# A change to a kernel

A Trainium2 kernel in raw Bass. Each change is traced through the code before it is run; then its result is given, and at the end why.

## The inputs

From the reference program:

~~~python
kernel_name = 'mk_seq_postln_d2_jaxref_r4_8a5948'
~~~

The reference program's inputs, by name, type and shape:

~~~text
L0_attn_x: float32 [4, 1024, 256]
L0_attn_Wq: float32 [256, 256]
L0_attn_Wk: float32 [256, 256]
L0_attn_Wv: float32 [256, 512]
L0_attn_Wg: float32 [256, 512]
L0_attn_Wgk1: float32 [256, 16]
L0_attn_Wgk2: float32 [16, 256]
L0_attn_bgk2: float32 [256]
L0_attn_Wo: float32 [512, 256]
L0_attn_rms_w: float32 [128]
L0_ffn_ln_gamma: float32 [256]
L0_ffn_ln_beta: float32 [256]
L0_ffn_router_w: float32 [8, 256]
L0_ffn_gate_up_w: float32 [8, 1536, 256]
L0_ffn_down_w: float32 [8, 256, 768]
L0_ffn_shared_gate_up_w: float32 [512, 256]
L0_ffn_shared_down_w: float32 [256, 256]
L1_attn_Wq: float32 [512, 256]
L1_attn_bq: float32 [512]
L1_attn_Wk: float32 [512, 256]
L1_attn_bk: float32 [512]
L1_attn_Wv: float32 [256, 256]
L1_attn_bv: float32 [256]
L1_attn_Wo: float32 [256, 256]
L1_attn_bo: float32 [256]
L1_attn_head_norm_w: float32 [16, 16]
L1_attn_lq1: float32 [16, 16]
L1_attn_lk1: float32 [16, 16]
L1_attn_lq2: float32 [16, 16]
L1_attn_lk2: float32 [16, 16]
L1_ffn_Wr: float32 [256, 8]
L1_ffn_Wi: float32 [8, 256, 256]
L1_ffn_Wo: float32 [8, 256, 256]
~~~

## The kernel

This version passes the check below. Parts that the changes do not touch are left out, as marked.

~~~python
from collections import namedtuple
from contextlib import ExitStack
import numpy as np
import concourse.bass as bass
from concourse import mybir
F32 = mybir.dt.float32
BF16 = mybir.dt.bfloat16
F32R = mybir.dt.float32r
I32 = mybir.dt.int32
U32 = mybir.dt.uint32
NT = 71
ALU = mybir.AluOpType
ACT = mybir.ActivationFunctionType
AX = mybir.AxisListType.X
HALF = (0, 1)
# ... lines 16 to 18 left out
        self.sem, self.n = sem, 0
    def on(self, ins):
        ins.then_inc(self.sem, 1)
        self.n += 1
        return self.n
# ... lines 24 to 34 left out
def mm3(e, o, lh, ll, rh, rl, start, stop):
    e.matmul(o, lh, rh, start=start, stop=False)
    e.matmul(o, lh, rl, start=False, stop=False)
    return e.matmul(o, ll, rh, start=False, stop=stop)
# ... lines 39 to 43 left out
        first = n if i == 0 else first
# ... lines 45 to 51 left out
    return e.activation(dst, tmp, ACT.Exp, scale=-0.5)
def layernorm_apply(e, K, tiles, outs):
    return [e.tensor_scalar(o, t, K.MV[:, i, 0:1], K.RS[:, i:i + 1], ALU.subtract, ALU.mult)
# ... lines 55 to 60 stand in the diff
    S = GLA(K.banks[0])
    sb = lambda n, s, d=F32: ctx.enter_context(nc.sbuf_tensor(n, s, d))
# ... lines 63 to 72 left out
    GAM, BET, RW = sb("GAM", [128, 256]), sb("BET", [128, 256]), sb("RW", [128, 2, 8])
# ... lines 74 to 78 left out
    GA, GE, GG = sb("GA", [128, 1024]), sb("GE", [128, 1024]), sb("GG", [128, 1024])
# ... lines 80 to 84 left out
    AT = sb("AT", [128, 16, 128])
    SG = sb("SG", [128, 4, 512])
# ... lines 87 to 92 stand in the diff
    xt_ld, xs_ld, xs_st = (S.g_xt0, S.g_xt1), (S.g_xs0, S.g_xs1), (S.g_st0, S.g_st1)
    nth = lambda t: 16 * (t // 2 + 1)
    ctx.close()
    turned = [list(range(8))]
    for t in range(8):
        turned.append([turned[-1][r] for r in (2, 5, 6, 3, 4, 1, 7, 0)])
    def sp(e):
# ... lines 100 to 105 left out
        for d, n in ((TRI, "c_tri"), (MSK, "c_msk"), (RMS, "rms"), (WO, "wo0")):
            e.dma_start(d[:], A[n]).then_inc(S.g_ld_tri, 16)
        e.dma_start(XTS[1][:].rearrange("p k b s -> p (k b) s"), A["xt"][1]).then_inc(S.g_xt1, 16)
        for t in HALF:
# ... lines 110 to 120 stand in the diff
                e.dma_start(x_out[:, :, u, :], XS[u % 2][:]).then_inc(xs_st[u % 2], 16)
# ... lines 122 to 127 left out
    def pool(e):
        for d, z in ((XG, 1.0), (QG, 0.0), (KZ, 0.0), (AT, 0.0), (ST8, 0.0)):
            e.memset(d[:], z).then_inc(S.g_cleared, 1)
        for t in range(9):
# ... lines 132 to 146 left out
            if t > 0:
# ... lines 148 to 151 left out
                e.wait_ge(own.pool.sem, n)
                e.tensor_tensor(nav[:, :, u, :], nav[:, :, u, :], BET[:].unsqueeze(1).to_broadcast([128, 4, 256]), ALU.add).then_inc(S.nr, 1)
# ... lines 154 to 159 stand in the diff
            if t == 0:
                e.wait_ge(S.g_xt0, 16)
                e.activation(XTH[:], XTS[0][:], ACT.Copy).then_inc(S.xhi, 1)
# ... lines 163 to 198 left out
            if t < 8:
                for h in HALF:
# ... lines 201 to 205 left out
                    e.activation(EP[:, h, :], PS[:, kb, :], ACT.Exp).then_inc(S.ep, 1)
# ... lines 207 to 212 stand in the diff
                        e.wait_ge(S.pe_kz, 2 * t + p + 1)
# ... lines 214 to 223 left out
            if t < 8:
# ... lines 225 to 230 left out
                if t < 7:
                    e.wait_ge(xt_ld[(t + 1) % 2], nth(t + 1))
                    e.wait_ge(S.pe_g, 4 * t + 4)
                    e.activation(XTH[:], XTS[(t + 1) % 2][:], ACT.Copy).then_inc(S.xhi, 1)
            if t > 0:
# ... lines 236 to 241 stand in the diff
                        if t > 0:
                            e.wait_ge(S.yy, 4 * t)
                        if b + hd:
                            e.wait_ge(own.act.sem, n)
                        n = own.act.on(e.activation(SQ[:], PS[:, bank[(3, 4, 7, 0)[b]], 128 * hd:128 * hd + 128], ACT.Square, accum_out=SS[:, 4 * b + hd:4 * b + hd + 1]))
# ... lines 247 to 253 stand in the diff
            xu = [XS[u % 2][:, b, :] for b in QUAD]
# ... lines 255 to 294 left out
            if t < 8:
                for h in HALF:
                    for p in HALF:
                        i = 2 * h + p
                        dst = AT[:].rearrange("p (b g) s -> p b g s", b=4)[:, 2 * p:2 * p + 2, 2 * h:2 * h + 2, :]
# ... lines 300 to 305 left out
                        for j in HALF:
# ... lines 307 to 312 stand in the diff
                    n = own.dve.on(a)
                e.wait_ge(own.dve.sem, n)
# ... lines 315 to 327 left out
            if t < 8:
                for c in HALF:
                    if c == 1 and t > 0:
                        turn_out()
                    for h in HALF:
                        for b in QUAD:
# ... lines 334 to 338 left out
                            else:
# ... lines 340 to 345 stand in the diff
                        e.wait_ge(S.sr, t + 1)
# ... lines 347 to 526 left out
    def done(e):
        e.wait_ge(S.lg, 8)
        e.wait_ge(S.nr, 8)
# ... lines 530 to 535 stand in the diff
        self.e, self.step, self.n = e, step, 0
    def wait(self):
        if self.n:
            self.e.wait_ge(self.step.sem, self.n)
    def put(self, ins):
        self.n = self.step.on(ins)
        return self.n
    def tt(self, o, x, y, op):
        self.wait()
        return self.put(self.e.tensor_tensor(o, x, y, op))
# ... lines 546 to 566 left out
    v.put(v.e.scalar_tensor_tensor(out=C.PB[:], in0=C.OH[:], scalar=-2.0, in1=C.PB[:], op0=ALU.mult, op1=ALU.add))
    top(C.M2, C.LG, C.R1)
def choice(sb, tag):
    t = [sb(n + tag, [128, 32, 8]) for n in ("LG", "PB", "OH", "T8")] + [sb(n + tag, [128, 32]) for n in ("M1", "M2", "R1")]
# ... lines 571 to 577 stand in the diff
    sb = lambda n, s, d=F32: ctx.enter_context(nc.sbuf_tensor(n, s, d))
    NALL = K.NALL
# ... lines 580 to 594 stand in the diff
    C = choice(sb, "a")
    t8 = lambda m: m.rearrange("p (t e) -> p t e", e=8)
# ... lines 597 to 603 stand in the diff
# ... lines 604 to 612 left out
    def sp(e):
        leave(e, K, before)
        for d, n in ((SLT, "c_slt"), (CNT, "c_cnt")):
# ... lines 616 to 623 stand in the diff
        residual(1)
        expert(0)
        expert(1)
# ... lines 627 to 635 stand in the diff
                e.wait_ge(xr_st[t % 2], nth(t))
                residual(t + 2)
            for x in {0: (2,), 1: (3, 4), 4: (5,), 5: (6,)}.get(t, ()):
                if x == 5:
                    e.wait_ge(S.pe_idx, 1)
# ... lines 641 to 647 stand in the diff
    def pool(e):
        leave(e, K, before)
        e.memset(ONE[:], 1.0).then_inc(S.m_one, 1)
# ... lines 651 to 658 left out
    def act(e):
        leave(e, K, before)
        def turned(t):
            for k in HALF:
                e.wait_ge(S.pe_snt, 2 * t + k + 1)
                if t > 0:
                    e.wait_ge(S.pe_sup, 4 * t)
                e.activation(SNT[:, k, :], PS[:, k, :], ACT.Copy).then_inc(S.snt, 1)
        def hidden(t):
            for n, f in enumerate((1, 0)):
                e.wait_ge(S.pe_sup, 4 * t + 2 * n + 1)
                if 2 * t + n:
                    e.wait_ge(S.shs, 2 * t + n)
                e.activation(SU, PS[:, 2 + 2 * f, :], ACT.Silu).then_inc(S.ssu, 1)
# ... lines 673 to 677 left out
        e.wait_ge(S.lgs, 1)
# ... lines 679 to 684 stand in the diff
        for t in range(1, 7):
            turned(t + 1)
# ... lines 687 to 692 stand in the diff
                e.wait_ge(S.pe_ht, s)
                if s > 1:
                    e.wait_ge(S.pe_dn, s - 1)
                e.activation(HB[:, 768:1536], PS[:, b0:b0 + 2, :].rearrange("p k s -> p (k s)")[:, 0:768], ACT.Copy).then_inc(S.ht, 1)
            if s < NT:
                gu = PS[:, 3 * (s % 2):3 * (s % 2) + 3, :].rearrange("p k s -> p (k s)")
# ... lines 699 to 705 stand in the diff
        def hidden(t):
            for n, f in enumerate((1, 0)):
                e.wait_ge(S.pe_sup, 4 * t + 2 * n + 2)
                e.wait_ge(S.ssu, 2 * t + n + 1)
                if t > 0:
                    e.wait_ge(S.pe_sdn, 2 * t)
                e.tensor_tensor(SHS[:, f, :], PS[:, 3 + 2 * f, :], SU, ALU.mult).then_inc(S.shs, 1)
        def added(t):
            for p in HALF:
                e.wait_ge(S.pe_sdn, 2 * t + p + 1)
                e.wait_ge(xr_ld[t % 2], nth(t))
                e.tensor_tensor(XR[t % 2][:, 2 * p:2 * p + 2, :], XR[t % 2][:, 2 * p:2 * p + 2, :],
                                PS[:, 2 + p, :].rearrange("p (b d) -> p b d", b=2), ALU.add).then_inc(S.sxa, 1)
        v.red(C.M1[:], K.LGA[:], ALU.max)
        v.wait()
        e.tensor_tensor(C.LG[:], K.LGA[:], UP8(C.M1[:]), ALU.subtract).then_inc(S.lgs, 1)
        e.wait_ge(S.probs, 1)
        choose_after(v, K, C)
# ... lines 724 to 729 stand in the diff
# ... lines 730 to 747 left out
        v.put(e.scalar_tensor_tensor(out=POS, in0=BT[:].unsqueeze(1).to_broadcast([128, 32, 8]), scalar=128.0, in1=POS, op0=ALU.mult, op1=ALU.add))
# ... lines 749 to 768 left out
        def index():
# ... lines 770 to 773 left out
            e.wait_ge(S.half, 2)
            e.tensor_copy(IDX[:], IDH[:]).then_inc(S.idx, 1)
        def experts():
# ... lines 777 to 785 stand in the diff
            v.wait()
            v.put(e.reciprocal(GT[0][:], GT[1][:]))
# ... lines 788 to 802 left out
        added(4)
        experts()
# ... lines 805 to 818 stand in the diff
                gu = PS[:, 3 * (s % 2):3 * (s % 2) + 3, :].rearrange("p k s -> p (k s)")
                e.wait_ge(S.si, s + 1)
                if s > 0:
# ... lines 822 to 828 stand in the diff
                e.wait_ge(S.pe_dn, s)
                if s > 2:
                    e.wait_ge(y_st[(s - 1) % 2], nth(s - 3))
                e.tensor_copy(YI[(s - 1) % 2][:], PS[:, 3 * ((s - 1) % 2) + 2, 0:256]).then_inc(S.yo, 1)
    def pe(e):
# ... lines 834 to 839 stand in the diff
                    e.wait_ge(S.snt, 2 * t - 1 + k)
# ... lines 841 to 865 left out
        def number_rows():
            e.wait_ge(S.hots, 2)
            for i in range(64):
                k, t = i // 32, i % 32
# ... lines 870 to 875 stand in the diff
        e.wait_ge(S.chosen, 1)
# ... lines 877 to 890 left out
# ... lines 891 to 914 stand in the diff
                for i in range(6):
                    a = e.transpose(PS[:, b1 + i // 4, 128 * (i % 4):128 * (i % 4) + 128], HI[:, 128 * i:128 * i + 128], idn[:])
                a.then_inc(S.pe_ht, 1)
# ... lines 918 to 926 stand in the diff
                e.wait_ge(S.ht, s)
# ... lines 928 to 941 left out
F16 = mybir.dt.float16
# ... lines 943 to 954 left out
def rope(nc, A, K, PS, D, own, before):
    ctx = ExitStack()
    S = ROPE(K.banks[0])
    sb = lambda n, s, d=F32: ctx.enter_context(nc.sbuf_tensor(n, s, d))
    X, GT, PI = K.X, K.GT, K.PI
# ... lines 960 to 973 left out
    MW, MB, RW, BD, CQ = (sb(n, [128, 2]) for n in ("MW", "MB", "RTW", "BD", "CQ"))
# ... lines 975 to 982 left out
    place = lambda i: (i // 8, i // 2 % 2, i % 2, i // 4 % 2)
# ... lines 984 to 1054 left out
        def high(i):
            e.wait_ge(S.r_sum, 2 * i + 2)
            if i >= NP:
                e.wait_ge(pp_st[i % NP], 16 * (i // NP))
            e.activation(PP[i % NP][:, 0, :, :], TT[i % NP][:, 0:2, :], ACT.Copy).then_inc(S.r_hi, 1)
# ... lines 1060 to 1121 left out
        def low(i):
            e.wait_ge(S.r_hi, i + 1)
            e.tensor_tensor(PP[i % NP][:, 1, :, :], TT[i % NP][:, 0:2, :], PP[i % NP][:, 0, :, :], ALU.subtract).then_inc(S.r_lo, 1)
# ... lines 1125 to 1243 left out
    return namedtuple("Stage", "pe dve act pool sp done")(pe, dve, act, pool, sp, done)
# ... lines 1245 to 1251 stand in the diff
    S = ATT(K.banks[1])
    s4 = lambda n, s, d=F32: keep.enter_context(nc.sbuf_tensor(n, s, d))
    sb = lambda n, s, d=F32: ctx.enter_context(nc.sbuf_tensor(n, s, d))
    X = K.X
    NE = 4
# ... lines 1257 to 1262 left out
    OT = s4("OT", [128, 1024])
    OA = [s4(f"OA{i}", [128, 8, 256]) for i in range(2)]
    OB = s4("OB", [128, 8, 256])
# ... lines 1266 to 1268 left out
    MS, ML = s4("MS", [128, 128]), s4("ML", [128, 128])
    QS = [sb(f"QS{i}", [128, 2, 1024], F16) for i in range(4)]
    KS = [sb(f"KS{i}", [128, 2, 1024], F16) for i in range(4)]
    VP = [sb(f"VP{i}", [128, 8, 288]) for i in range(2)]
    E = sb("E", [128, NE, 4, 512])
# ... lines 1274 to 1278 left out
    qk_ld = (S.a_qk0, S.a_qk1, S.a_qk2, S.a_qk3)
# ... lines 1280 to 1292 stand in the diff
    order = []
    def turn(key, sem, value):
        n = len(order)
        turns[key] = (2 * (n % 2), order[n - 2] if n > 1 else None)
        order.append((sem, value))
    for w in range(-2, 32):
        for s in range(24):
            if w + 2 < 32 and s in unit_of:
# ... lines 1301 to 1307 stand in the diff
                if s == 9:
# ... lines 1309 to 1320 left out
    pairs_free = order[-2:]
    pv = lambda k: PS[:, k:k + 2, :]
    flat2 = lambda k: pv(k).rearrange("p k s -> p (k s)")
    singles = (4, 5, 6)
    def span(m):
        p, kt = blocks[m % 12]
        q0 = max(128 * kt, 512 * p)
# ... lines 1328 to 1370 left out
    def pool(e):
# ... lines 1372 to 1409 left out
        for w in range(32):
            for s in range(24):
                m = 12 * w + s // 2
                p, kt, q0, n = span(m)
# ... lines 1414 to 1420 stand in the diff
                    add_heads(w - 1)
# ... lines 1422 to 1444 left out
    def act(e):
# ... lines 1446 to 1454 left out
        def put_rows(v):
# ... lines 1456 to 1462 left out
            e.activation(MT[:], PS[0:32, kb, 0:128], ACT.Copy, scale=-1.0 / MAXUNIT).then_inc(S.mhi, 1)
        for w in range(-2, 32):
            for s in range(24):
# ... lines 1466 to 1487 stand in the diff
                if w >= 8 and w % 8 == 0 and s == 23:
# ... lines 1489 to 1495 left out
            if w < 0:
# ... lines 1497 to 1509 stand in the diff
        if v > 1:
# ... lines 1511 to 1523 left out
        kb, _ = turns["out", b, q]
# ... lines 1525 to 1622 left out
    def pe(e):
        before.done(e)
        def products(m, half):
            w = m // 12
            b, g = w // 8, w % 8
            p, kt, q0, n = span(m)
            if half == 0:
                if kt == 0:
                    if p == 1:
                        e.wait_ge(S.ot0, w + 1)
                    elif w > 0:
                        e.wait_ge(S.ot1, w)
# ... lines 1635 to 1644 stand in the diff
                a = e.matmul(PS[32 * jj:32 * jj + 32, 7, 512 - n + c0:512 - n + c1], VP[b % 2][:, kt, 17 * hd:17 * hd + 32],
                             E[:, m % NE, jj, c0:c1], start=kt == 0 and half == 0, stop=True, skip_group_check=True)
            if c1 == n:
                a.then_inc(S.pe_av, 1)
        def maximum(v, s):
            parts = units[unit_of[s]]
# ... lines 1651 to 1655 left out
# ... lines 1656 to 1662 stand in the diff
                    e.matmul(PS[:, kb + x, 0:n * len(parts)].rearrange("p (z s) -> p z s", s=n)[:, :, n - 128:n], IDB[:],
# ... lines 1664 to 1675 left out
        for w in range(-2, 32):
            for s in range(24):
                if w + 2 < 32 and s in unit_of:
                    maximum(w + 2, s)
# ... lines 1680 to 1701 stand in the diff
                    if s == 9:
                        pe_join(e, b)
                    if s in (12, 17):
# ... lines 1705 to 1716 stand in the diff
def mix(nc, A, K, PS, D, own, out, at, keep):
    S = MIX(K.banks[2])
    T = at.S
    X, OA, OB = K.X, at.OA, at.OB
    sb = lambda n, s, d=F32: keep.enter_context(nc.sbuf_tensor(n, s, d))
# ... lines 1722 to 1734 left out
    kinds = []
# ... lines 1736 to 1738 left out
    for i, (what, n, k) in enumerate(kinds):
        freed = (S.tx, 2 * n + k + 1) if what == "x" else (S.clo, n + 1)
        uses[what, n, k] = (4 + i % 3, i)
        kinds[i] = freed
# ... lines 1743 to 1749 stand in the diff
        for x in range(8):
            e.dma_start(WI[:, x], A["wi"][x]).then_inc(S.x_ld_w, 16)
# ... lines 1752 to 1758 left out
        def turned(n, k):
            bank, _ = uses["x", n, k]
            xf = XF[n % 2]
            c = slice(512 * n, 512 * n + 512)
            e.wait_ge(S.pe_tx, 2 * n + k + 1)
            if k == 0:
                if n > 1:
                    e.wait_ge(S.pe_lg2, n - 1)
                    e.wait_ge(S.zlo, n - 1)
                else:
                    e.wait_ge(T.pe_pj, 6)
            e.activation(xf[:, k, :], PS[:, bank, :], ACT.Copy).then_inc(S.tx, 1)
            if k == 1:
                e.wait_ge(S.tx, 2 * n + 2)
                e.activation(ZH[:, :, c], xf, ACT.Copy).then_inc(S.zhi, 1)
# ... lines 1774 to 1798 left out
        def turned(n):
            c = slice(512 * n, 512 * n + 512)
            e.wait_ge(S.zhi, n + 1)
            e.tensor_tensor(ZL[:, :, c], XF[n % 2], ZH[:, :, c].bitcast(F32), ALU.subtract).then_inc(S.zlo, 1)
# ... lines 1803 to 1869 left out
        def turned(n, k):
            bank, _ = uses["x", n, k]
            e.wait_ge(*free_of(("x", n, k)))
            e.wait_ge(T.xd, n + 1)
            for i in QUAD:
                a = e.transpose(PS[:, bank, 128 * i:128 * i + 128], X[:, 4 * n + i, 128 * k:128 * k + 128], idn[:])
            a.then_inc(S.pe_tx, 1)
# ... lines 1877 to 1925 left out
def program(nc, A, out):
    with ExitStack() as ctx:
        PS = ctx.enter_context(nc.psum_tensor("PS", [128, 8, 512], F32))
        sb = lambda n, s, d=F32, c=ctx: c.enter_context(nc.sbuf_tensor(n, s, d))
        small = dict(IDN=sb("IDN", [128, 128]), EPS=sb("EPS", [128, 4]), ST=sb("ST", [128, 4, 6]), MV=sb("MV", [128, 4, 2]),
                     LV=sb("LV", [128, 4]), RS=sb("RS", [128, 4]), IREV=sb("IREV", [128, 8]), SCL=sb("SCL", [128, 1]),
# ... lines 1932 to 1944 stand in the diff
        st_gla = gla(nc, A, K, PS, D, own)
        st_moe = moe(nc, A, K, PS, D, own, st_gla)
        first.close()
        K = K._replace(X=sb("X", [128, 32, 256]))
        st_rope = rope(nc, A, K, PS, D, own, st_moe)
        late = ExitStack()
        st_att, parts = attention(nc, A, K, PS, D, own, st_rope, late)
# ... lines 1952 to 1975 left out
def layout(inputs):
# ... lines 1977 to 1992 left out
# ... lines 1993 to 2006 stand in the diff
# ... lines 2007 to 2016 left out
    row = np.arange(128) // 2 % 8
# ... lines 2018 to 2040 left out
~~~

## The check

Each version is built for the chip and then run in the instruction-level simulator with its race detector on. The run must end, and the outputs must be finite and agree with the reference within bounds. A version can fail by a data race, a semaphore race, a deadlock, NaN or inf, wrong values, a read of memory that it has not written, or a refusal by the build. The simulator fills memory that was never written with NaN and refuses most reads of bytes that still belong to an earlier tile.

## Change 1, to the kernel above

~~~diff
--- before.py
+++ after.py
@@ -55,6 +55,7 @@
             for i, (t, o) in enumerate(zip(tiles, outs))]
 GLA = group("""g_ld_first g_ld_w g_ld_tri g_ld_out g_xt0 g_xt1 g_xs0 g_xs1 g_st0 g_st1 g_nst g_cleared
     pe_x1 pe_qk pe_g2 pe_v pe_yt pe_tri pe_wo pe_at pe_kz pe_g pe_ob pe_sk pe_o pe_nt pe_lg
+    g_ws g_wst wphi wplo
     xhi xlo whi wlo xg ga gg vv yt ep em qg kd kg at kz sga sg ss sr yy xa mv1 rs1 mv2 rs2 n2 nr ntt lg""")
 def gla(nc, A, K, PS, D, own):
     ctx = ExitStack()
@@ -87,6 +88,7 @@
     Y, YT = sb("Y", [128, 4, 512]), sb("YT", [128, 16, 128])
     ST8 = sb("S", [128, 2, 2, 4, 128])
     SQ = sb("SQ", [128, 128])
+    WIN, WPH, WPL = sb("WIN", [128, 1536]), sb("WPH", [128, 1536], F16), sb("WPL", [128, 1536], F16)
     SS, SL, SR = sb("SS", [128, 16]), sb("SL", [128, 16]), sb("SR", [128, 16])
     raw = {n: (Y if n in "qv" else YT)[:].rearrange("p a b -> p (a b)")[:, c:c + 2 * w].rearrange("p (k w) -> p k w", k=2)
            for n, c, w in (("q", 0, 256), ("k", 0, 256), ("v", 1024, 512), ("g", 1024, 512))}
@@ -110,11 +112,27 @@
             e.dma_start(XS[t][:], x_in[:, :, t, :]).then_inc(xs_ld[t], 16)
         for d, n in ((GAM, "gam"), (BET, "bet"), (RW, "rw")):
             e.dma_start(d[:], A[n]).then_inc(S.g_ld_out, 16)
+        def weights(c):
+            if c > 0:
+                e.wait_ge(S.wplo, c)
+            e.dma_start(WIN[:], A["we"][c // 2][:, 1536 * (c % 2):1536 * (c % 2) + 1536]).then_inc(S.g_ws, 16)
+        def pairs(c):
+            e.wait_ge(S.wplo, c + 1)
+            for d, o in ((WPH, 0), (WPL, 3072)):
+                e.dma_start(D.WP[c // 2][:, o + 1536 * (c % 2):o + 1536 * (c % 2) + 1536], d[:]).then_inc(S.g_wst, 16)
+        weights(0)
         for t in range(9):
+            if t > 0:
+                pairs(2 * t - 1)
+                if t < 8:
+                    weights(2 * t)
             if t < 6:
                 e.wait_ge(S.xlo, t + 1)
                 e.wait_ge(S.pe_x1, t + 1)
                 e.dma_start(XTS[t % 2][:].rearrange("p k b s -> p (k b) s"), A["xt"][t + 2]).then_inc(xt_ld[t % 2], 16)
+            if t < 8:
+                pairs(2 * t)
+                weights(2 * t + 1)
             if t > 0:
                 u = t - 1
                 e.wait_ge(S.mv2, u + 1)
@@ -154,6 +172,17 @@
     def act(e):
         def explog():
             e.preload_act_table_set("natural_log_exp_and_others")
+        def high(c):
+            e.wait_ge(S.g_ws, 16 * (c + 1))
+            if c > 0:
+                e.wait_ge(S.g_wst, 32 * c)
+            n = own.act.on(e.activation(WPH[:], WIN[:], ACT.Square, accum_out=K.WSS[:, c:c + 1]))
+            e.wait_ge(own.act.sem, n)
+            n = own.act.on(e.activation(K.WSC[:, c:c + 1], K.WSS[:, c:c + 1], ACT.Ln, bias=K.EPS[:, 3:4], scale=2.0 ** -30))
+            e.wait_ge(own.act.sem, n)
+            n = own.act.on(e.activation(K.WSC[:, c:c + 1], K.WSC[:, c:c + 1], ACT.Exp, scale=-0.5))
+            e.wait_ge(own.act.sem, n)
+            e.activation(WPH[:], WIN[:], ACT.Copy, scale=K.WSC[:, c:c + 1]).then_inc(S.wphi, 1)
         for t in range(9):
             u = t - 1
             bank = turned[t]
@@ -207,6 +236,7 @@
                     if t > 0:
                         e.wait_ge(S.kd, 2 * t)
                     e.activation(EM[:, h, :], PS[:, kb, :], ACT.Exp, scale=-1.0).then_inc(S.em, 1)
+                high(2 * t)
                 for p in HALF:
                     for c in HALF:
                         r = slice(64 * c, 64 * c + 64)
@@ -236,6 +266,12 @@
                 e.wait_ge(S.mv2, u + 1)
                 rsqrt(e, own.act, K, K.RS[:, 0:4], K.MV[:, 0:4, 1], K.LV[:, 0:4], 1.0, 0).then_inc(S.rs2, 1)
             if t < 8:
+                high(2 * t + 1)
+                if t == 0:
+                    e.wait_ge(S.g_ld_out, 48)
+                    for i, d in enumerate((GAM, BET)):
+                        n = own.act.on(e.activation(GE[:, 256 * i:256 * i + 256], d[:], ACT.Square, accum_out=K.GBN[:, i:i + 1]))
+                    e.wait_ge(own.act.sem, n)
                 for b in QUAD:
                     for hd in QUAD:
                         e.wait_ge(S.pe_o, 8 * t + 4 + b + 1)
@@ -247,7 +283,11 @@
                 e.wait_ge(own.act.sem, n)
                 rsqrt(e, own.act, K, SR[:], SS[:], SL[:], 1.0 / 128, 0).then_inc(S.sr, 1)
     def dve(e):
-        ln_free = [0]
+        def low(c):
+            e.wait_ge(S.wphi, c + 1)
+            if c > 0:
+                e.wait_ge(S.g_wst, 32 * c)
+            e.scalar_tensor_tensor(out=WPL[:], in0=WIN[:], scalar=K.WSC[:, c:c + 1], in1=WPH[:], op0=ALU.mult, op1=ALU.subtract).then_inc(S.wplo, 1)
         for t in range(9):
             u = t - 1
             bank = turned[t]
@@ -307,6 +347,8 @@
                             a = e.copy_predicated(dst[:, j], MSK[:].unsqueeze(1).to_broadcast([128, 2, 128]),
                                                   PS[:, bank[1 + i], 256 * j:256 * j + 256].rearrange("p (h s) -> p h s", h=2))
                         a.then_inc(S.at, 1)
+            if t < 8:
+                low(2 * t)
             if t > 0:
                 e.wait_ge(S.rs1, u + 1)
                 for a in layernorm_apply(e, K, xu, xu):
@@ -340,6 +382,7 @@
                                 e.wait_ge(S.g_cleared, 5)
                             e.scalar_tensor_tensor(out=ST8[:, 1 - c, h, b, :], in0=ST8[:, c, h, b, :], scalar=ecol,
                                                    in1=PS[:, bank[5 + h], 128 * b:128 * b + 128], op0=ALU.mult, op1=ALU.add).then_inc(S.ss, 1)
+                low(2 * t + 1)
                 for b in QUAD:
                     for hd in QUAD:
                         c = slice(128 * hd, 128 * hd + 128)
@@ -530,6 +573,7 @@
         e.wait_ge(S.g_st0, 64)
         e.wait_ge(S.g_st1, 64)
         e.wait_ge(S.g_nst, 128)
+        e.wait_ge(S.g_wst, 512)
     return namedtuple("Stage", "pe dve act pool sp done")(pe, dve, act, pool, sp, done)
 class Vector:
     def __init__(self, e, step):
@@ -571,7 +615,7 @@
     return namedtuple("Choice", "LG PB OH T8 M1 M2 R1")(*t)
 MOE = group("""m_ld_cnt m_ld_shared m_ld_we m_xr0 m_xr1 m_st0 m_st1 m_one m_y0 m_y1
     pe_snt pe_sup pe_sdn pe_cnt pe_xt pe_up0 pe_up pe_ht pe_dn
-    snt ssu shs sxa lgs probs chosen gap gexp pos place te row hot wgt hots pe_idx half idx xit si hh ht yo""")
+    snt ssu shs sxa lgs probs chosen gap gexp pos place te row hot pe_ss qs qr un gsc xsc xih wgt hots pe_idx half idx xit si hh ht yo""")
 def moe(nc, A, K, PS, D, own, before):
     ctx = ExitStack()
     S = MOE(K.banks[1])
@@ -580,15 +624,18 @@
     nav = NALL[:].rearrange("p (b t) d -> p b t d", b=4)
     x_out = D.XR.rearrange("p (b t) d -> p b t d", b=4)
     WALL = sb("WALL", [128, 8 * 4608])
-    SLT, ONE, CNT = sb("SLT", [128, 128]), sb("ONE", [128, 128]), sb("CNT", [128, 233])
+    SLT, ONE, CNT = sb("SLT", [128, 128]), sb("ONE", [128, 128]), sb("CNT", [128, 241])
     INC = sb("INC", [128, 32, 8])
     TL, IT, BT = (sb(n, [128, 8]) for n in ("TL", "IT", "BT_"))
-    TE, TI = sb("TE", [128, 72]), sb("TI", [128, 72], I32)
+    TE, TI = sb("TE", [128, 72]), sb("TI", [128, 144], I32)
+    TEF = sb("TEF", [128, 144])
     PF, TF, RF = sb("PF", [128, 2, 32]), sb("TF", [128, 2, 32]), sb("RF", [128, 2, 32])
     IDH, IDX = sb("IDH", [128, 72]), sb("IDX", [128, 72], U32)
     XB = sb("XB", [128, 3, 256])
     XI = [XB[:, i, :] for i in range(3)]
-    XIT = [sb(f"XIT{i}", [128, 2, 128]) for i in range(2)]
+    XIH, XIL = [[sb(f"XI{n}{i}", [128, 2, 128], F16) for i in range(2)] for n in "HL"]
+    QNS, UN, GSC = sb("QNS", [128, 4]), sb("UN", [128, 1]), sb("GSC", [128, 1])
+    XSC, POSR = sb("XSC", [128, 2, 72]), sb("POSR", [128, 256])
     SI, HB = sb("SI", [128, 768]), sb("HB", [128, 1536])
     HI, HT = HB[:, 0:768], HB[:, 768:1536].rearrange("p (i s) -> p i s", s=128)
     YI = [sb(f"YI{i}", [128, 256]) for i in range(2)]
@@ -597,7 +644,9 @@
     CC, TOT = t8(SI[:, 0:256]), t8(SI[:, 256:512])
     C32 = SI[:, 512:768].rearrange("p (e t) -> p e t", t=32)
     CT = t8(SI[:, 0:576])
-    POS = t8(XIT[0][:].rearrange("p k s -> p (k s)"))
+    POS = t8(POSR[:])
+    ISC = POSR[:, 0:16]
+    W16 = WALL[:].bitcast(F16)
     at = lambda c, n, k: WALL[:, 7 * 4608 + c:7 * 4608 + c + n].rearrange("p (k n) -> p k n", k=k)
     SGU, SNT, SDN, SHS, XR0 = at(0, 1024, 2), at(1024, 1024, 2), at(2048, 512, 2), at(2560, 1024, 2), at(3584, 1024, 4)
     spare = [WALL[:, 4608 * x:4608 * x + 4608].bitcast(BF16) for x in (5, 6)]
@@ -616,8 +665,13 @@
             e.dma_start(d[:], A[n]).then_inc(S.m_ld_cnt, 16)
         for d, n in ((SGU, "sgu"), (SDN, "sdn")):
             e.dma_start(d, A[n]).then_inc(S.m_ld_shared, 16)
-        def expert(x, c0=0, c1=4608):
+        def pairs(x, c0=0, c1=6144):
+            e.dma_start(W16[:, 9216 * x + c0:9216 * x + c1], D.WP[x][:, c0:c1]).then_inc(S.m_ld_we, 16)
+        def second(x, c0=3072, c1=4608):
             e.dma_start(WALL[:, 4608 * x + c0:4608 * x + c1], A["we"][x][:, c0:c1]).then_inc(S.m_ld_we, 16)
+        def expert(x):
+            pairs(x)
+            second(x)
         def residual(t):
             e.dma_start(XR[t % 2], x_out[:, :, t, :]).then_inc(xr_ld[t % 2], 16)
         residual(0)
@@ -627,9 +681,10 @@
         for t in range(8):
             if t == 7:
                 e.wait_ge(S.m_st0, nth(6))
-                expert(7, 3584, 4608)
+                second(7, 3584, 4608)
                 e.wait_ge(S.pe_sdn, 16)
-                expert(7, 2048, 3584)
+                pairs(7, 4096, 6144)
+                second(7, 3072, 3584)
             e.wait_ge(S.sxa, 2 * t + 2)
             e.dma_start(x_out[:, :, t, :], XR[t % 2]).then_inc(xr_st[t % 2], 16)
             if t < 6:
@@ -641,7 +696,7 @@
                 expert(x)
             if t == 6:
                 e.wait_ge(S.pe_sup, 32)
-                expert(7, 0, 2048)
+                pairs(7, 0, 4096)
         for s in range(NT):
             e.wait_ge(S.yo, s + 1)
             e.dma_start(D.YS[128 * s:128 * s + 128, :], YI[s % 2][:]).then_inc(y_st[s % 2], 16)
@@ -679,6 +734,10 @@
         e.activation(C.PB[:], C.LG[:], ACT.Exp).then_inc(S.probs, 1)
         e.wait_ge(S.gap, 1)
         e.activation(C.R1[:], C.R1[:], ACT.Exp).then_inc(S.gexp, 1)
+        e.wait_ge(S.qs, 2)
+        n = own.act.on(e.activation(QNS[:], QNS[:], ACT.Ln, bias=K.EPS[:, 3:4]))
+        e.wait_ge(own.act.sem, n)
+        e.activation(QNS[:], QNS[:], ACT.Exp, scale=0.5).then_inc(S.qr, 1)
         hidden(0)
         turned(1)
         hidden(1)
@@ -687,6 +746,14 @@
             if t < 3:
                 weigh(t - 1)
             hidden(t + 1)
+        def high(s):
+            e.wait_ge(S.pe_xt, s + 1)
+            e.wait_ge(S.xsc, 2)
+            if s > 1:
+                e.wait_ge(S.pe_up, s - 1)
+            for k in HALF:
+                e.activation(XIH[s % 2][:, k, :], PS[:, 6 + s % 2, 128 * k:128 * k + 128], ACT.Copy, scale=XSC[:, k, s:s + 1]).then_inc(S.xih, 1)
+        high(0)
         for s in range(NT + 1):
             if s > 0:
                 b0 = 3 * ((s - 1) % 2)
@@ -699,7 +766,9 @@
                 e.wait_ge(S.pe_up, s + 1)
                 if s > 0:
                     e.wait_ge(S.hh, s)
-                e.activation(SI[:], gu[:, 0:768], ACT.Silu).then_inc(S.si, 1)
+                e.activation(SI[:], gu[:, 0:768], ACT.Silu, scale=UN[:, 0:1]).then_inc(S.si, 1)
+            if s + 1 < NT:
+                high(s + 1)
     def dve(e):
         leave(e, K, before)
         v = Vector(e, own.dve)
@@ -724,6 +793,10 @@
         v.wait()
         e.tensor_tensor(C.R1[:], C.M2[:], C.M1[:], ALU.subtract).then_inc(S.gap, 1)
         e.tensor_tensor(CC, C.OH[:], C.LG[:], ALU.add).then_inc(S.chosen, 1)
+        e.wait_ge(S.pe_ss, 1)
+        e.tensor_copy(QNS[:], K.GBN[:]).then_inc(S.qs, 1)
+        e.wait_ge(S.qs, 1)
+        e.tensor_reduce(QNS[:, 2:3], PS[:, 7, 0:16], AX, ALU.add).then_inc(S.qs, 1)
         hidden(0)
         added(0)
         pre = PS[:, 6, 0:256].rearrange("p (t e) -> p t e", e=8)
@@ -777,9 +850,30 @@
             v.tt(CT, IT[:].unsqueeze(1).to_broadcast([128, 72, 8]), CNT[:, 32:104].unsqueeze(2).to_broadcast([128, 72, 8]), ALU.is_le)
             v.red(TE[:], CT, ALU.add)
             v.wait()
-            v.put(e.tensor_scalar(TE[:], TE[:], 7.0, 4608.0, ALU.min, ALU.mult))
+            v.put(e.tensor_scalar(TE[:], TE[:], 7.0, None, ALU.min))
             v.wait()
-            e.tensor_copy(TI[:], TE[:]).then_inc(S.te, 1)
+            v.put(e.tensor_scalar(TEF[:, 0:72], TE[:], 4608.0, None, ALU.mult))
+            v.put(e.tensor_scalar(TEF[:, 72:144], TE[:], 9216.0, None, ALU.mult))
+            v.wait()
+            e.tensor_copy(TI[:], TEF[:]).then_inc(S.te, 1)
+        def scales():
+            e.wait_ge(S.qr, 1)
+            n = own.dve.on(e.scalar_tensor_tensor(out=UN[:], in0=QNS[:, 0:1], scalar=16.0, in1=QNS[:, 1:2], op0=ALU.mult, op1=ALU.add))
+            v.n = n
+            v.wait()
+            e.scalar_tensor_tensor(out=UN[:], in0=UN[:], scalar=2.0 ** -30, in1=QNS[:, 2:3], op0=ALU.mult, op1=ALU.mult).then_inc(S.un, 1)
+            e.wait_ge(S.un, 1)
+            e.reciprocal(GSC[:], UN[:]).then_inc(S.gsc, 1)
+            v.put(e.reciprocal(ISC, K.WSC[:]))
+            e.wait_ge(S.gsc, 1)
+            v.wait()
+            v.put(e.tensor_scalar(ISC, ISC, GSC[:, 0:1], None, ALU.mult))
+            for k in HALF:
+                v.tt(CT, TE[:].unsqueeze(2).to_broadcast([128, 72, 8]), CNT[:, 233:241].unsqueeze(1).to_broadcast([128, 72, 8]), ALU.is_equal)
+                v.tt(CT, CT, ISC.rearrange("p (x k) -> p k x", k=2)[:, k].unsqueeze(1).to_broadcast([128, 72, 8]), ALU.mult)
+                v.wait()
+                e.tensor_reduce(XSC[:, k, :], CT, AX, ALU.add).then_inc(S.xsc, 1)
+                e.wait_ge(S.xsc, k + 1)
         def gates():
             e.wait_ge(S.gexp, 1)
             v.put(e.tensor_scalar(GT[1][:], C.R1[:], 1.0, None, ALU.add))
@@ -805,14 +899,18 @@
         hidden(5)
         gates()
         added(5)
-        for t in (6, 7):
-            hidden(t)
-            added(t)
+        hidden(6)
+        scales()
+        added(6)
+        hidden(7)
+        added(7)
         def turned(s):
-            e.wait_ge(S.pe_xt, s + 1)
-            if s > 1:
-                e.wait_ge(S.pe_up, s - 1)
-            e.tensor_copy(XIT[s % 2][:], PS[:, 6 + s % 2, 0:256].rearrange("p (k s) -> p k s", k=2)).then_inc(S.xit, 1)
+            for k in HALF:
+                e.wait_ge(S.xih, 2 * s + k + 1)
+                if s > 1:
+                    e.wait_ge(S.pe_up, s - 1)
+                e.scalar_tensor_tensor(out=XIL[s % 2][:, k, :], in0=PS[:, 6 + s % 2, 128 * k:128 * k + 128], scalar=XSC[:, k, s:s + 1],
+                                       in1=XIH[s % 2][:, k, :], op0=ALU.mult, op1=ALU.subtract).then_inc(S.xit, 1)
         turned(0)
         for s in range(NT + 1):
             if s < NT:
@@ -822,7 +920,7 @@
                     e.wait_ge(S.pe_ht, s)
                 else:
                     e.wait_ge(S.m_st1, nth(7))
-                e.tensor_tensor(HI, gu[:, 768:1536], SI[:], ALU.mult).then_inc(S.hh, 1)
+                e.scalar_tensor_tensor(out=HI, in0=gu[:, 768:1536], scalar=UN[:, 0:1], in1=SI[:], op0=ALU.mult, op1=ALU.mult).then_inc(S.hh, 1)
             if s + 1 < NT:
                 turned(s + 1)
             if s > 0:
@@ -834,6 +932,12 @@
         leave(e, K, before)
         idn = K.IDN
         wide = lambda r, off, n: WALL[:, bass.ds(r + off, n)]
+        high = lambda r, off, n: W16[:, bass.ds(r + off, n)]
+        def up_rows(o, s, r, c):
+            e.wait_ge(S.xit, 2 * s + 2)
+            for k in HALF:
+                a = mm3(e, o, XIH[s % 2][:, k, :], XIL[s % 2][:, k, :], high(r, 1536 * k + 512 * c, 512), high(r, 3072 + 1536 * k + 512 * c, 512), k == 0, k == 1)
+            return a
         def turn(t):
             for k in HALF:
                 if t > 0:
@@ -870,6 +974,8 @@
                 e.wait_ge(S.hot, 2 * k + 2)
                 a = e.matmul(PS[:, 7, 0:144].rearrange("p (q s) -> p q s", q=2), ROW[k][:, t, :], TIL[k][:, :, t, :], start=i == 0, stop=i == 63)
             a.then_inc(S.pe_idx, 1)
+        e.wait_ge(S.m_one, 1)
+        e.matmul(PS[:, 7, 0:16], ONE[:], K.WSS[:], start=True, stop=True).then_inc(S.pe_ss, 1)
         turn(0)
         up(0)
         turn(1)
@@ -891,24 +997,23 @@
         def turn_rows(s):
             e.wait_ge(K.gathered[(s + 2) % 3], 16 * (s // 3 + 1))
             if s > 1:
-                e.wait_ge(S.xit, s - 1)
+                e.wait_ge(S.xit, 2 * s - 2)
             for k in HALF:
                 a = e.transpose(PS[:, 6 + s % 2, 128 * k:128 * k + 128], XI[(s + 2) % 3][:, 128 * k:128 * k + 128], idn[:])
             a.then_inc(S.pe_xt, 1)
         turn_rows(0)
         e.wait_ge(S.sxa, 16)
         e.wait_ge(S.te, 1)
-        e.wait_ge(S.m_ld_we, 160)
+        e.wait_ge(S.m_ld_we, 288)
         for s in range(NT + 1):
             b0, b1 = 3 * (s % 2), 3 * ((s - 1) % 2)
             if s < NT:
                 r = e.value_load(TI[0:1, s:s + 1], min_val=0, max_val=7 * 4608)
-                e.wait_ge(S.xit, s + 1)
+                r16 = e.value_load(TI[0:1, 72 + s:73 + s], min_val=0, max_val=7 * 9216)
                 if s > 1:
                     e.wait_ge(S.ht, s - 1)
                 for c in HALF:
-                    for k in HALF:
-                        a = e.matmul(PS[:, b0 + c, :], XIT[s % 2][:, k, :], wide(r, 1536 * k + 512 * c, 512), start=k == 0, stop=k == 1)
+                    a = up_rows(PS[:, b0 + c, :], s, r16, c)
                 a.then_inc(S.pe_up0, 1)
             if s > 0:
                 e.wait_ge(S.hh, s)
@@ -918,9 +1023,7 @@
             if s < NT:
                 if s > 1:
                     e.wait_ge(S.yo, s - 1)
-                for k in HALF:
-                    a = e.matmul(PS[:, b0 + 2, :], XIT[s % 2][:, k, :], wide(r, 1536 * k + 1024, 512), start=k == 0, stop=k == 1)
-                a.then_inc(S.pe_up, 1)
+                up_rows(PS[:, b0 + 2, :], s, r16, 2).then_inc(S.pe_up, 1)
             if s + 1 < NT:
                 turn_rows(s + 1)
             if s > 0:
@@ -1245,7 +1348,6 @@
 ATT = group("""a_ld_m a_ld_w a_ld_lq a_qk0 a_qk1 a_qk2 a_qk3 a_row0 a_row1 a_row2 a_row3 a_vp0 a_vp1
     pe_mx mx mxc pe_nm mhi mlow pe_sc ex sel pe_av ot0 ot1 pe_hd ohs rcp nlr hd oa sq1 sq2 ms rt osc1 osc2 pe_pj pj pe_op op mv4 rs4 xd
     ones_k lam1 lam2 lamx nlam hnw bo idb mr""")
-LAG = 2
 MAXUNIT = 2.0 ** 15
 def attention(nc, A, K, PS, D, own, before, keep):
     ctx = ExitStack()
@@ -1280,13 +1382,22 @@
     row_ld = (S.a_row0, S.a_row1, S.a_row2, S.a_row3)
     vp_ld = (S.a_vp0, S.a_vp1)
     last = lambda i, y: (i, y, 128 * (i // 4 * 4), 128 * (i % 4 + 1))
-    units = [[(i, y, 0, 512)] for i in range(4, 8) for y in HALF]
-    units += [[last(i, y)] for i in (2, 3, 6, 7) for y in HALF]
-    units += [[last(i, y) for y in HALF] for i in (1, 5)] + [[last(i, y) for y in HALF for i in (0, 4)]]
-    slots = [2 * n + s for n in range(12) for s in HALF if 2 * n + s not in (3, 7, 11, 15, 21)]
-    unit_of = dict(zip(slots, range(19)))
+    left = [[(i, y, 0, 512)] for i in range(4, 8) for y in HALF]
+    right = [[last(i, y)] for i in (3, 7) for y in HALF]
+    shorter = [[last(i, y)] for i in (2, 6) for y in HALF]
+    short = [[last(i, y) for y in HALF] for i in (1, 5)] + [[last(i, y) for y in HALF for i in (0, 4)]]
+    placed = dict(zip((5, 9, 13, 15, 16, 19, 21, 22), left)) | dict(zip((0, 2, 8, 10), right))
+    placed |= dict(zip((1, 6, 14, 18), shorter)) | dict(zip((11, 12, 3), short))
+    units = [placed[s] for s in sorted(placed)]
+    unit_of = {s: u for u, s in enumerate(sorted(placed))}
+    weighted = {5: (0, 0), 6: (0, 1), 7: (1, 0), 8: (1, 1), 9: (2, 0), 10: (3, 0)} | {13 + k: (4 + k // 2, k % 2) for k in range(10)}
+    weighted |= {23: (9, 0), 24: (9, 1), 25: (10, 0), 26: (11, 0)}
     NU = len(units)
     blocks = [(p, kt) for p in HALF for kt in range(4 * p + 4)]
+    heads_two = [128 * min(4 * p + 4 - kt, 4) <= 256 for p, kt in blocks]
+    exps = [2 if two else 4 for two in heads_two]
+    first_exp = [sum(exps[:j]) for j in range(13)]
+    exps_to = lambda m: first_exp[12] * (m // 12) + first_exp[m % 12]
     def tail(w):
         return (w - 9) // 8 if w >= 9 and w % 8 == 1 else None
     turns = {}
@@ -1301,7 +1412,7 @@
                 turn(("max", w + 2, s), S.mx, NU * (w + 2) + unit_of[s] + 1)
             if w >= 1 and s == 4 and w + 1 < 32:
                 turn(("rows", w + 1), S.mhi, 2 * w + 4)
-            if w >= 1 and s == 6:
+            if w >= 1 and s == 5:
                 turn(("heads", w - 1), S.ohs, w)
             if tail(w) is not None:
                 b = tail(w)
@@ -1414,7 +1525,7 @@
                 if w >= 1 and s == 5 and w + 1 < 32:
                     low_rows(w + 1)
                 if s % 2 and q0 == 128 * kt:
-                    e.wait_ge(S.ex, 4 * m + 4)
+                    e.wait_ge(S.ex, exps_to(m + 1))
                     e.affine_select(out=E[:, m % NE, :, 0:128], in_=E[:, m % NE, :, 0:128], pattern=[[0, 4], [1, 128]],
                                     compare_op=ALU.is_ge, fill=0.0, base=0, channel_multiplier=-1).then_inc(S.sel, 1)
                 if w >= 1 and s == 12:
@@ -1466,22 +1577,24 @@
                 if w >= 0:
                     m = 12 * w + s // 2
                     p, kt, q0, n = span(m)
-                    for x in HALF:
-                        i = 48 * w + 2 * s + x
+                    two = heads_two[m % 12]
+                    for x in HALF if not two or s % 2 == 0 else ():
+                        i = exps_to(m) + (x if two else 2 * (s % 2) + x)
                         e.wait_ge(S.pe_sc, i + 1)
                         if m >= NE:
                             e.wait_ge(S.pe_av, m - NE + 1)
                         elif i == 0:
                             e.wait_ge(S.mr, 1)
-                        e.activation(E[:, m % NE, 2 * (s % 2) + x, 0:n], PS[:, singles[i % 3], 0:n], ACT.Exp, scale=K.SCL[:]).then_inc(S.ex, 1)
+                        if two:
+                            dst, src = E[:, m % NE, x:4:2, 0:n], PS[:, singles[i % 3], 0:2 * n].rearrange("p (y s) -> p y s", y=2)
+                        else:
+                            dst, src = E[:, m % NE, 2 * (s % 2) + x, 0:n], PS[:, singles[i % 3], 0:n]
+                        e.activation(dst, src, ACT.Exp, scale=K.SCL[:]).then_inc(S.ex, 1)
                     if s == 11:
-                        e.wait_ge(S.pe_av, 12 * w + 4)
-                        if w > 0:
-                            e.wait_ge(S.pe_hd, w)
-                        e.activation(OT[:, 0:512], PS[:, 7, :], ACT.Copy).then_inc(S.ot0, 1)
+                        out_of(e, w, 0)
                 if w >= 1 and s == 3:
-                    second_half(e, w - 1)
-                if w >= 1 and s == 7:
+                    out_of(e, w - 1, 1)
+                if w >= 1 and s == 6:
                     take_heads(e, w - 1)
                 if w >= 1 and s == 4 and w + 1 < 32:
                     put_rows(w + 1)
@@ -1497,13 +1610,13 @@
                 put_rows(w + 2)
             if w == -2:
                 lambdas()
-        second_half(e, 31)
+        out_of(e, 31, 1)
         take_heads(e, 31)
-    def second_half(e, w):
-        e.wait_ge(S.pe_av, 12 * w + 12)
+    def out_of(e, w, p):
+        e.wait_ge(S.pe_av, 12 * w + 8 * p + 4)
         if w > 0:
             e.wait_ge(S.pe_hd, w)
-        e.activation(OT[:, 512:1024], PS[:, 7, :], ACT.Copy).then_inc(S.ot1, 1)
+        e.activation(OT[:, 512 * p:512 * p + 512], PS[:, 7, :], ACT.Copy).then_inc((S.ot0, S.ot1)[p], 1)
     def take_heads(e, v):
         kb, _ = turns["heads", v]
         e.wait_ge(S.pe_hd, v + 1)
@@ -1635,10 +1748,8 @@
                 if q0 == 128 * kt:
                     e.wait_ge(S.sel, 8 * w + kt + 1)
                 else:
-                    e.wait_ge(S.ex, 4 * m + 4)
+                    e.wait_ge(S.ex, exps_to(m + 1))
                 e.wait_ge(vp_ld[b % 2], 16 * (b // 2 + 1))
-            elif n <= 256:
-                return
             c0, c1 = (256 * half, min(n, 256 * half + 256))
             for jj in QUAD:
                 hd = 2 * g + jj // 2
@@ -1656,7 +1767,7 @@
             i, y, c0, n = parts[0]
             masked = c0 + n == 128 * (i + 1)
             if masked:
-                if v == 0 and unit_of[s] < 9:
+                if v == 0:
                     e.wait_ge(S.idb, 1)
                     e.wait_ge(S.mr, 1)
                 for x in HALF:
@@ -1680,22 +1791,28 @@
                 if w >= 0:
                     m = 12 * w + s // 2
                     p, kt, q0, n = span(m)
-                    y = s % 2
-                    for x in HALF:
-                        i = 48 * w + 2 * s + x
-                        r = slice(64 * x, 64 * x + 50)
-                        if i > 2:
-                            e.wait_ge(S.ex, i - 2)
-                        e.wait_ge(row_ld[w % 4], 64 * (w // 4 + 1))
-                        if i == 0:
-                            e.wait_ge(S.ones_k, 128)
-                        e.matmul(PS[:, singles[i % 3], 0:n], KS[w % 4][r, y, 128 * kt:128 * kt + 128], QS[w % 4][r, y, q0:q0 + n],
-                                 start=True, stop=True).then_inc(S.pe_sc, 1)
-                if w >= 0 and m >= LAG:
-                    products(m - LAG, s % 2)
+                    two = heads_two[m % 12]
+                    for y in (HALF if s % 2 == 0 else ()) if two else (s % 2,):
+                        for x in HALF:
+                            i = exps_to(m) + (x if two else 2 * y + x)
+                            r = slice(64 * x, 64 * x + 50)
+                            if i > 2:
+                                e.wait_ge(S.ex, i - 2)
+                            e.wait_ge(row_ld[w % 4], 64 * (w // 4 + 1))
+                            if i == 0:
+                                e.wait_ge(S.ones_k, 128)
+                            c = n * y if two else 0
+                            a = e.matmul(PS[:, singles[i % 3], c:c + n], KS[w % 4][r, y, 128 * kt:128 * kt + 128], QS[w % 4][r, y, q0:q0 + n],
+                                         start=True, stop=True)
+                            if y == 1 or not two:
+                                a.then_inc(S.pe_sc, 1)
+                if w >= 0 and s in weighted:
+                    products(12 * w + weighted[s][0], weighted[s][1])
+                if w >= 1 and s + 24 in weighted:
+                    products(12 * w - 12 + weighted[s + 24][0], weighted[s + 24][1])
                 if w >= 1 and s == 4 and w + 1 < 32:
                     put_rows(w + 1)
-                if w >= 1 and s == 6:
+                if w >= 1 and s == 5:
                     pe_heads(e, w - 1)
                 if tail(w) is not None:
                     b = tail(w)
@@ -1705,12 +1822,11 @@
                         pe_out(e, b, s // 17)
             if w < 0:
                 put_rows(w + 2)
-        for m in range(384 - LAG, 384):
-            products(m, 0)
-            products(m, 1)
+        for s in (24, 25, 26):
+            products(372 + weighted[s][0], weighted[s][1])
         pe_heads(e, 31)
     stage = namedtuple("Stage", "pe dve act pool sp")(pe, dve, act, pool, sp)
-    parts = dict(S=S, OA=OA, OB=OB, MS=MS, turns=turns, pairs_free=pairs_free, roots=roots, join_out=join_out, root4=root4, means=means, out_add=out_add,
+    parts = dict(S=S, OA=OA, OB=OB, MS=MS, turns=turns, pairs_free=pairs_free, exps=exps_to(384), roots=roots, join_out=join_out, root4=root4, means=means, out_add=out_add,
                  norm_x=norm_x, pe_heads=pe_heads, pe_join=pe_join, pe_out=pe_out)
     return stage, namedtuple("Parts", parts)(**parts)
 MIX = group("""x_ld_w x_ld_r x_st0 x_st1 pe_tx tx zhi zlo pe_jn chi clo pe_lg2 lgs2 probs2 wts1 wts2 comb pe_y yadd mv5 rs5 yn""")
@@ -1743,7 +1859,7 @@
     last_free = kinds[-3:]
     def free_of(key):
         bank, i = uses[key]
-        return kinds[i - 3] if i > 2 else (T.ex, 32 * 48 - 2 + i)
+        return kinds[i - 3] if i > 2 else (T.ex, at.exps - (at.exps - 1 - i) % 3)
     def sp(e):
         e.wait_ge(T.pe_av, 384)
         e.dma_start(RW2[:], A["wr2"]).then_inc(S.x_ld_r, 16)
@@ -1932,13 +2048,14 @@
                      GT=[sb(f"GT{i}", [128, 32]) for i in range(2)], PI=[sb(f"PI{i}", [128, 32], U32) for i in range(2)])
         first = ExitStack()
         small.update(NALL=sb("NALL", [128, 32, 256], F32, first), LGA=sb("LGA", [128, 32, 8], F32, first), X=None,
-                     banks=[[ctx.enter_context(nc.semaphore(f"s{i}_{j}")) for j in range(n)] for i, n in enumerate((57, 53, 22))],
+                     WSS=sb("WSS", [128, 16], F32, first), WSC=sb("WSC", [128, 16], F32, first), GBN=sb("GBN", [128, 4], F32, first),
+                     banks=[[ctx.enter_context(nc.semaphore(f"s{i}_{j}")) for j in range(n)] for i, n in enumerate((61, 53, 22))],
                      left=ctx.enter_context(nc.semaphore("left")), cleared=ctx.enter_context(nc.semaphore("cleared")),
                      gathered=[ctx.enter_context(nc.semaphore(f"gathered{i}")) for i in range(3)], fetched=[ctx.enter_context(nc.semaphore(f"fetched{i}")) for i in range(2 * AHEAD + 2)])
         K = namedtuple("Kept", small)(**small)
         dram = lambda n, s, d=F32: nc.dram_tensor(n, s, d, kind="Internal").ap()
         D = dict(XN=dram("x_normed", (4096, 256)), YS=dram("ys_sorted", (128 * NT, 256)), XR=dram("x_resid", (128, 32, 256)),
-                 PARTS=dram("parts", (2, 4, 2, 4, 128, 1024), F16), VP=dram("values", (4, 128, 8, 288)))
+                 PARTS=dram("parts", (2, 4, 2, 4, 128, 1024), F16), VP=dram("values", (4, 128, 8, 288)), WP=dram("pairs_of_weights", (8, 128, 6144), F16))
         D = namedtuple("Dram", D)(**D)
         own = {n: Step(ctx.enter_context(nc.semaphore(f"own_{n}"))) for n in ("dve", "act", "pool")}
         own = namedtuple("Own", own)(**own)
@@ -1993,14 +2110,14 @@
     a["c_tri"] = up.astype(np.float32) / 16
     a["c_msk"] = up.astype(np.int32)
     a["c_idn"] = np.eye(128, dtype=np.float32)
-    a["c_eps"] = np.tile(np.array([1e-5, 1e-6, 1.0, 0.0], np.float32), (128, 1))
+    a["c_eps"] = np.tile(np.array([1e-5, 1e-6, 1.0, 1e-28], np.float32), (128, 1))
     a["c_irev"] = np.tile(np.arange(8, 0, -1).astype(np.float32), (128, 1))
     tk = lambda w: kc(np.ascontiguousarray(w.T))
     a["rw"] = tk(f("L0_ffn_router_w"))
     a["we"] = np.stack([np.concatenate([tk(g).reshape(128, -1), tk(d).reshape(128, -1)], 1)
                         for g, d in zip(f("L0_ffn_gate_up_w"), f("L0_ffn_down_w"))])
     a["c_slt"] = (i[:, None] < i[None, :]).astype(np.float32)
-    a["c_cnt"] = np.concatenate([np.tile(np.concatenate([128.0 * np.arange(32), np.arange(72), np.arange(128)]), (128, 1)), i[:, None]], 1).astype(np.float32)
+    a["c_cnt"] = np.concatenate([np.tile(np.concatenate([128.0 * np.arange(32), np.arange(72), np.arange(128)]), (128, 1)), i[:, None], np.tile(np.arange(8), (128, 1))], 1).astype(np.float32)
     a["sgu"], a["sdn"] = tk(f("L0_ffn_shared_gate_up_w")), tk(f("L0_ffn_shared_down_w"))
     order = np.array([32 * (2 * g + y) + 16 * c + 8 * h + d
                       for c in range(2) for h in range(2) for g in range(8) for d in range(8) for y in range(2)])
~~~

### Trace

1. Hunks in order.
- GLA: semaphores g_ws, g_wst, wphi, wplo; buffers WIN (fp32), WPH, WPL (fp16), each [128,1536].
- gla sp: `weights(c)` loads WIN; `pairs(c)` stores WPH/WPL to D.WP.
- gla act: `high(c)` writes WSS, WSC, WPH; at t == 0, Squares of GAM/BET into GE with accum into `K.GBN[:, i:i + 1]`.
- gla dve: `low(c)` writes WPL; `ln_free` removed. done waits g_wst 512.
- MOE: 8 more semaphores; CNT 241, TI 144, TEF, XIH/XIL, QNS, UN, GSC, XSC, POSR, ISC, W16.
- moe sp: experts split into `pairs` and `second`.
- moe act: Ln/Exp on QNS, `high(s)`, Silu scale UN.
- moe dve: QNS copied from GBN, reduce of bank 7, `scales()`, new `turned`.
- moe pe: WSS matmul into bank 7, `up_rows`, m_ld_we 288.
- attention: new units, weighted, exps_to, two-head scores, `out_of`, slot moves.
- mix `free_of`; program: WSS, WSC, GBN [128,4], bank 0 size 61, D.WP; layout: eps, c_cnt.

2. Weight pipeline counts. sp issues weights(0); t=0: pairs(0), weights(1); t=1: pairs(1), weights(2), pairs(2), weights(3); t=8: pairs(15). That is 16 pairs of two DMAs, 16×32 = 512, matching done. weights(c) waits wplo ≥ c, so low(c−1) has read WIN, and low(c−1) waited wphi ≥ c, so act's reads have ended too. One WIN load is in flight at a time, so g_ws ≥ 16(c+1) is unambiguous. high(c) waits g_wst ≥ 32c, both stores of pairs(c−1), and pairs(c) cannot issue before low(c). No WAR is open on WPH or WPL.

3. Can the pipeline deadlock? high(1) at t=0 needs pairs(0) and weights(1), which need low(0). dve issues low(0) after the AT copies of t=0, and those do not depend on high(1), which act issues later. high(2) at t=1 needs pairs(1), which needs low(1), issued before dve's yy loop of t=0. sp's pairs(2t) precedes the store of u = t−1, which waits mv2. The waits of dve on the `XS` reloads behind those stores lie in lines left out. The printed lines show no cycle.

4. GE as scratch at t == 0. act writes `GE[:, 0:512]` after g_ld_out ≥ 48. The other users of GE are in lines left out, so the order against them cannot be settled here.

5. Who writes GBN? It is declared `GBN=sb("GBN", [128, 4], F32, first)`. The only writer is `for i, d in enumerate((GAM, BET))` with `accum_out=K.GBN[:, i:i + 1]`, so i = 0, 1 and columns 0 and 1. GBN is a new name, so no left-out line of the passing version writes it, and the pool memset list holds only XG, QG, KZ, AT, ST8. Columns 2 and 3 stay unwritten.

6. Who reads GBN? In moe dve, `e.tensor_copy(QNS[:], K.GBN[:])` reads all four columns, bytes 8 to 15 of each partition included. This read of never-written SBUF happens on every schedule. Its content is NaN fill. Next, `tensor_reduce(QNS[:, 2:3], PS[:, 7, 0:16], ...)` replaces column 2, after qs ≥ 1. Column 3 keeps the unwritten content, and act runs `Ln` and `Exp` over `QNS[:]`, all four columns. `scales()` reads only QNS columns 0:1, 1:2, 2:3, so the NaN does not reach UN or the outputs. The fault is the read itself.

7. Bank 7 in moe. The WSS matmul is first on pe, after m_one ≥ 1. WSS was written in gla, and `leave` follows done, whose g_wst ≥ 512 implies high(15). dve reads bank 7 after pe_ss ≥ 1. `number_rows` writes bank 7 after hots ≥ 2, raised later than that reduce. Whether the pe_cnt matmul uses bank 7 is in lines left out; dve reads its result from bank 6 (`pre = PS[:, 6, 0:256]`).

8. Semaphores of moe. The old list has 9+1+9+24 = 43 names with m_one counted, and 8 more gives 51, within the 53 of bank 1. GLA grows by 4 and bank 0 goes from 57 to 61.

9. m_ld_we. Experts 0 to 6 give 14 DMAs, and expert 7 gives pairs(0,4096), second(3584,4608), pairs(4096,6144), second(3072,3584), 4 more. 18×16 = 288 agrees. pairs(7,0,4096) covers fp32 columns 0 to 2048 (SGU, SNT), after pe_sup 32. pairs(7,4096,6144) covers 2048 to 3072 and second covers 3072 to 3584 (SDN, SHS), after pe_sdn 16. These are the old regions under the old waits.

10. Banks 6/7 in the expert loop. act `high(s)` reads after pe_xt ≥ s+1; dve `turned(s)` k=0 waits only xih ≥ 2s+1. It then reads columns 0:128 of bank 6+s%2 while act's k=1 activation may read columns 128:256 of the same bank on the same partitions. The Trainium skill page "PSUM — Partial Sum Buffer" states that ScalarE and VectorE reads of one bank and quadrant collide even at disjoint columns. This is a possible bank conflict, met after step 6. The pe overwrite at s+2 waits xit ≥ 2s+2, which implies both act reads.

11. dve writes it in `scales()`, after the POS readers of earlier dve steps; most of those lines are left out. `CT` in SI is reused before Silu(0), which needs pe_up, hence xit, hence xsc 2. W16 offsets peak at 7×9216+3072+1536+1024+512 = 70656 ≤ 73728.

12. Attention counts. n per block is 512, 384, 256, 128, then 512 ×5, 384, 256, 128, so exps total 4+4+2+2+20+4+2+2 = 40 per w and 1280 overall. With two heads the order of i is x0, x1, x0, x1, each with start=True into disjoint columns, and nothing accumulates. Wait ex ≥ i−2 frees the bank i%3. In products, half 1 is now never called for n ≤ 256 (weighted holds only (2,0), (3,0), (10,0), (11,0)), so the removed return is unneeded. pe_av per w remains 12.

13. E slot and order. Exp of m=4 at s=8 waits pe_av for m=0, done at s=6. m=8 at s=16 needs m=4, done at s=14. m=12 at s=0 needs m=8, done at s=22; m=13 at s=2 needs (9,1), done at slot 24. out_of(w,0) at s=11 needs pe_av 12w+4 from s=10. No cycle appears.

14. free_of. i=0 gives 1280 − 1279%3 = 1279, the count of exp 1278, and 1278%3 = 0 is bank 4. i=1 gives 1280 (bank 5), i=2 gives 1278 (exp 1277, bank 6). All three match.

15. Ranking. The read of GBN columns 2 and 3 is certain and comes early in moe, before the possible bank conflict of step 10. Since the NaN stays out of the outputs, it could go unreported, and then step 10 would be next. The forecast is a failure by reading unwritten memory at the GBN copy.

Verdict before the run: it reads memory that it has not written, or goes out of bounds (chance of passing: 22 in 100).

### Result

The version read memory that it had not written, or went out of bounds.

~~~text
RuntimeError: Attempt to read data for sbuf tensor GBN (id: 22) accessed memory that's partially uninitialized
~~~

## Trying a fix

Step 6 found this fault. The message's GBN is `K.GBN`, declared [128, 4]; the gla Squares fill columns 0 and 1, and `e.tensor_copy(QNS[:], K.GBN[:])` reads all four. Narrowing only that copy would leave QNS column 3 unwritten for the Ln and Exp, so both of those must stop at column 2.

~~~diff
--- before.py
+++ after.py
@@ -736,7 +736,7 @@
         e.activation(C.R1[:], C.R1[:], ACT.Exp).then_inc(S.gexp, 1)
         e.wait_ge(S.qs, 2)
-        n = own.act.on(e.activation(QNS[:], QNS[:], ACT.Ln, bias=K.EPS[:, 3:4]))
+        n = own.act.on(e.activation(QNS[:, 0:3], QNS[:, 0:3], ACT.Ln, bias=K.EPS[:, 3:4]))
         e.wait_ge(own.act.sem, n)
-        e.activation(QNS[:], QNS[:], ACT.Exp, scale=0.5).then_inc(S.qr, 1)
+        e.activation(QNS[:, 0:3], QNS[:, 0:3], ACT.Exp, scale=0.5).then_inc(S.qr, 1)
         hidden(0)
         turned(1)
@@ -795,5 +795,5 @@
         e.tensor_tensor(CC, C.OH[:], C.LG[:], ALU.add).then_inc(S.chosen, 1)
         e.wait_ge(S.pe_ss, 1)
-        e.tensor_copy(QNS[:], K.GBN[:]).then_inc(S.qs, 1)
+        e.tensor_copy(QNS[:, 0:2], K.GBN[:, 0:2]).then_inc(S.qs, 1)
         e.wait_ge(S.qs, 1)
         e.tensor_reduce(QNS[:, 2:3], PS[:, 7, 0:16], AX, ALU.add).then_inc(S.qs, 1)
~~~

The copy now reads only the two written columns, the reduce supplies column 2, and Ln and Exp cover exactly the three columns that `scales()` uses. No wait, count or buffer size changes. The remaining risk is a second fault hidden behind this early stop: the bank conflict of step 10, a race over left-out uses of GE or SI, or the new attention order. A pass is more likely than not. Chance of passing: 72 in 100.

The patched version failed with a data race.

~~~text
PsumBankConflict: PSUM bank conflict (core 0): DVE READ(PS) and the earlier Activation READ(PS) both use PSUM bank 6, partitions 0-31, and nothing orders them: the earlier instruction is Activation instruction #510 and engine DVE is only synchronized with Activation instructions through #509. Two engines may not access one 2048-byte PSUM bank within the same 32-partition quadrant at the same time, reads included and whether or not their bytes overlap (here partitions 0-127 on Activation and 0-127 on DVE): the bank is one single-ported RAM per partition and the hardware does not arbitrate. On trn2 the NEFF runs to completion and NRT reports TRAINIUM_NC_ERROR_TYPE_PSUM_COLLISION (NRT_EXEC_COMPLETED_WITH_ERR, code 1004), a colliding read can return corrupted data and a colliding Activation or DVE write is mostly dropped; measured for every pairing of a PE write, an Activation read or write and a DVE read or write in one block, clean across quadrants and across banks. Order the two with a semaphore wait, or put them on different banks. (neuron-cc's scheduler fences such pairs, in a pass 
~~~

### A second try, on top of the first

The first fault is gone: the GBN read no longer stops the run, and the conflict of step 10, which it hid, now shows. On Activation, `high(s)` reads bank 6 + s%2 once for each k. In `turned(s)`, DVE waits on Activation only for `xih` ≥ 2s + k + 1, so at k = 0 it is ordered after the first read, likely the message's #509, and not after the second, #510. Both engines cover partitions 0-127 of bank 6, so their disjoint columns do not help. The change introduced this wait with the split over `HALF`. The repair puts both Activation reads before the first DVE read: wait for 2s + 2. No reverse wait is needed, since `high(s + 2)` follows `pe_xt`, whose transposes wait for `xit` ≥ 2s + 2.

~~~diff
--- before.py
+++ after.py
@@ -907,5 +907,5 @@
         def turned(s):
             for k in HALF:
-                e.wait_ge(S.xih, 2 * s + k + 1)
+                e.wait_ge(S.xih, 2 * s + 2)
                 if s > 1:
                     e.wait_ge(S.pe_up, s - 1)
~~~

Both Activation reads of a bank now end before DVE reads it, and the tensor engine still refills it only after DVE. `high(s)` waits for nothing that `turned(s)` supplies in the same step, so the longer wait closes no cycle. `xih` still rises by two a step. The risk lies beyond this point: the attention reordering, with its turns and left-out waits, and the numerical bounds of the fp16 pairs. Chance of passing: 77 in 100.

The patched version passed the check.

The run confirms that both faults are closed and that the longer wait makes no cycle; the patched version was not run on a chip. The last patch cures the conflict: every DVE read of the bank now follows both Activation reads. It gives up the overlap of DVE's k = 0 step with Activation's k = 1 step. The counts of `xih` and `xit` and the fp16 pairs stay as the change made them.

## Why change 1 failed

The deciding rule for the first fault shows in its message: the simulator refuses most reads that cover unwritten bytes, here the `tensor_copy` of `GBN`, even when nothing uses the value. Only the checker objects to this read, since the code overwrites column 2 and `scales()` never reads column 3. `GBN` and `QNS` are new, so the version before the change had no such read.

The second fault is one that a chip would meet. The Trainium skill page "PSUM — Partial Sum Buffer" states that two engines that access one bank and quadrant at the same time collide, reads included, at disjoint columns too. Before the change, one DVE copy per step read the transposed rows, and no Activation instruction in the printed expert loop touched banks 6 and 7.

The trace in hindsight. Steps 5 and 6 decided the first fault, and step 10 the second: its bank conflict appeared once the first read was mended. Step 1 ("8 more semaphores") and step 8 ("8 more gives 51") are false. The change adds 7 names (pe_ss, qs, qr, un, gsc, xsc, xih), so 43 + 7 = 50, within 53. The first result settles step 15's doubt that the read "could go unreported": the simulator stopped on it. Step 10's "waits only xih" is inexact: for s > 1 `turned` also waits `S.pe_up, s - 1`, which does not order it after act's second read. Steps 3, 4 and 11, the bank 7 order in step 7 and the block sizes in step 12 rested on left-out lines; the patched version passed with all of them as they were.

To carry over. When a change adds a small statistics tensor that is filled column by column through `accum_out`, count the columns written against the declared width and against every whole-tensor `[:]` read of it. When it splits one engine's reads of a PSUM bank over two engines, order them wherever they share a bank and a 32-partition quadrant, even if their columns are disjoint.
